# A change to a kernel

A Trainium2 kernel in raw Bass for eight cores. Each change is traced through the code before it is run; then its result is given, and at the end why.

## The inputs

From the reference program:

~~~python
kernel_name = 'mk_recurrent_d1_jaxref_2048_6749d9'
def setup_inputs(seed: int = 0):
    np.random.seed(seed)
    _w = jnp.asarray
    def _L0_attn_setup():
        import jax, jax.numpy as jnp
        import numpy as np
        D_MODEL = 2048
        N_HEADS = 16
        HEAD_DIM = D_MODEL // N_HEADS
        SCALE = HEAD_DIM ** (-0.5)
        key = jax.random.key(seed)
        ks = jax.random.split(key, 9)
        B, L, D = (4, 4096, D_MODEL)
        s = 1.0 / np.sqrt(D)
        inp = {'x': jax.random.normal(ks[0], (B, L, D), dtype=jnp.float32)}
        inp['Wq'] = jax.random.normal(ks[1], (D, D), dtype=jnp.float32) * s
        inp['bq'] = jnp.zeros((D,), dtype=jnp.float32)
        inp['Wk'] = jax.random.normal(ks[2], (D, D), dtype=jnp.float32) * s
        inp['bk'] = jnp.zeros((D,), dtype=jnp.float32)
        inp['Wv'] = jax.random.normal(ks[3], (D, D), dtype=jnp.float32) * s
        inp['bv'] = jnp.zeros((D,), dtype=jnp.float32)
        inp['Wo'] = jax.random.normal(ks[4], (D, D), dtype=jnp.float32) * s
        inp['bo'] = jnp.zeros((D,), dtype=jnp.float32)
        return inp
    _L0_attn_in = _L0_attn_setup()
    def _L0_ffn_setup():
        import jax, jax.numpy as jnp
        import numpy as np
        HIDDEN = 2048
        INTER = 8192
        SCALE = 64.0
        def fwht(x):
            orig_shape = x.shape
            n = orig_shape[-1]
            x = x.reshape(-1, n)
            h = 1
            while h < n:
                x = x.reshape(-1, n // (2 * h), 2, h)
                a, b = (x[:, :, 0, :], x[:, :, 1, :])
                x = jnp.stack([a + b, a - b], axis=2).reshape(-1, n)
                h *= 2
            return (x / jnp.sqrt(jnp.asarray(n, x.dtype))).reshape(orig_shape)
        key = jax.random.key(seed)
        ks = jax.random.split(key, 8)
        inp = jax.random.normal(ks[0], (4, 2048, HIDDEN), dtype=jnp.float32)
        SU_ug = jnp.where(jax.random.bernoulli(ks[1], 0.5, (HIDDEN,)), 1.0, -1.0).astype(jnp.float32)
        SU_dp = jnp.where(jax.random.bernoulli(ks[2], 0.5, (INTER,)), 1.0, -1.0).astype(jnp.float32)
        Wscale_ug = jax.random.uniform(ks[3], (2 * INTER,), jnp.float32, 0.5, 1.5)
        Wscale_dp = jax.random.uniform(ks[4], (HIDDEN,), jnp.float32, 0.5, 1.5)
        W_up = jax.random.normal(ks[5], (INTER, HIDDEN), dtype=jnp.float32) * 0.02
        W_gate = jax.random.normal(ks[6], (INTER, HIDDEN), dtype=jnp.float32) * 0.02
        W_down = jax.random.normal(ks[7], (HIDDEN, INTER), dtype=jnp.float32) * 0.02
        return {'input': inp, 'SU_ug': SU_ug, 'SU_dp': SU_dp, 'Wscale_ug': Wscale_ug, 'Wscale_dp': Wscale_dp, 'W_up': W_up, 'W_gate': W_gate, 'W_down': W_down}
    _L0_ffn_in = _L0_ffn_setup()
    _d = {
        "L0_attn_x": _L0_attn_in["x"],
        "L0_attn_Wq": _L0_attn_in["Wq"],
        "L0_attn_bq": _L0_attn_in["bq"],
        "L0_attn_Wk": _L0_attn_in["Wk"],
        "L0_attn_bk": _L0_attn_in["bk"],
        "L0_attn_Wv": _L0_attn_in["Wv"],
        "L0_attn_bv": _L0_attn_in["bv"],
        "L0_attn_Wo": _L0_attn_in["Wo"],
        "L0_attn_bo": _L0_attn_in["bo"],
        "L0_ffn_SU_ug": _L0_ffn_in["SU_ug"],
        "L0_ffn_SU_dp": _L0_ffn_in["SU_dp"],
        "L0_ffn_Wscale_ug": _L0_ffn_in["Wscale_ug"],
        "L0_ffn_Wscale_dp": _L0_ffn_in["Wscale_dp"],
        "L0_ffn_W_up": _L0_ffn_in["W_up"],
        "L0_ffn_W_gate": _L0_ffn_in["W_gate"],
        "L0_ffn_W_down": _L0_ffn_in["W_down"],
    }
    _x0 = _d["L0_attn_x"]
    _d["L0_attn_x"] = jax.random.normal(jax.random.fold_in(jax.random.key(seed), 1), (8, 2048, 2048), dtype=_x0.dtype)
    del _x0
    return _d
~~~

## The kernel

This version passes the check below. Parts that the changes do not touch are left out, as marked.

~~~python
import numpy as np
import ml_dtypes
from contextlib import ExitStack
import concourse.bass as bass
import concourse.mybir as mybir
from concourse.bass_utils import run_bass_kernel_spmd
F32 = mybir.dt.float32
BF16 = mybir.dt.bfloat16
AF = mybir.ActivationFunctionType
ALU = mybir.AluOpType
T = 2048
D = 2048
II = 8192
SCALE = float(128 ** -0.5)
R2048 = float(1.0 / np.sqrt(2048.0))
R8192 = float(1.0 / np.sqrt(8192.0))
# ... lines 17 to 22 left out
NJ = 128
NQ = 2 * NJ
J_UG, J_WO, J_D = 24, 88, 96
# ... lines 26 to 28 left out
def half_of(n):
    return n % 4 // 2
def last_quad(j):
    return 4 * (j // 2) + 2 + j % 2
def kind(n):
# ... lines 34 to 39 left out
def part(n):
    return (job(n) - J_D) // 8
# ... lines 42 to 46 left out
class Ctr:
    def __init__(self, ctx, nc, name):
        self.h = ctx.enter_context(nc.semaphore(name))
        self.n = 0
    def inc(self, instr, k=1):
        instr.then_inc(self.h, k)
        self.n += k
        return self.n
def side_plan():
# ... lines 56 to 58 left out
        plan[(13 + i // 2, (2, 5)[i % 2])] = ("z2", i)
# ... lines 60 to 66 stand in the diff
        n = 4 * (j // 2) - 3 + 2 * (j % 2)
        for i, (m, s) in enumerate([(n, 0), (n, 1), (n, 2), (n, 3), (n, 5), (n, 6), (n + 1, 0), (n + 1, 1)]):
            plan[(m, s)] = ("s2", 8 * (j - J_D) + i)
# ... lines 70 to 72 left out
SIDE_NO = {PLAN[k]: i for i, k in enumerate(sorted(PLAN))}
def build_program():
    nc = bass.Bass("TRN2", target_bir_lowering=False)
    x_d = nc.dram_tensor("x", [T, D], F32, kind="ExternalInput").ap()
    xT_d = nc.dram_tensor("xT", [D, T], F32, kind="ExternalInput").ap()
    wj_d = nc.dram_tensor("wj", [J_D, 2, 128, 2048], F32, kind="ExternalInput").ap()
    wd_d = nc.dram_tensor("wd", [NJ - J_D, 2, 128, 2048], F32, kind="ExternalInput").ap()
    cols_d = nc.dram_tensor("cols", [128, 288], F32, kind="ExternalInput").ap()
    mats_d = nc.dram_tensor("mats", [128, 512], BF16, kind="ExternalInput").ap()
# ... lines 82 to 91 stand in the diff
        sb = lambda *a: gctx.enter_context(nc.sbuf_tensor(*a))
        sem = lambda name: Ctr(gctx, nc, name)
        bset = sb("bset", [128, 7 * 8192], BF16)
        b5d = bset[:].rearrange("p (b h k t) -> p b h k t", b=7, h=2, k=8)
        wring = [sb(f"wring{i}", [128, 7 * 1024], BF16) for i in range(2)]
        raw = [sb(f"raw{i}", [128, 2048], F32) for i in range(2)]
        stg = sb("stg", [128, 6 * 512], F32)
        mw = [stg[:, i * 512:(i + 1) * 512] for i in range(2)]
        vr = [stg[:, (2 + i) * 512:(3 + i) * 512] for i in range(2)]
        qb = [stg[:, (4 + i) * 512:(5 + i) * 512] for i in range(2)]
        f16 = sb("f16", [128, 4096], F32)
        mats = sb("mats_s", [128, 512], BF16)
        h128b, s2b, identb, k16b = [mats[:, i * 128:(i + 1) * 128] for i in range(4)]
        cols = sb("cols_s", [128, 288], F32)
        bqc, bkc, bvc, boc, suc, dsc = [cols[:, i * 16:(i + 1) * 16] for i in range(6)]
# ... lines 107 to 113 stand in the diff
                xnnat = [x_.enter_context(nc.sbuf_tensor(f"xnnat{i}", [128, D], BF16)) for i in range(2)]
                h128su = x_.enter_context(nc.sbuf_tensor("h128su", [128, 16 * 128], BF16))
                stats = [x_.enter_context(nc.sbuf_tensor(f"stats{i}", [128, 24], F32)) for i in range(2)]
                aggr = [x_.enter_context(nc.sbuf_tensor(f"aggr{i}", [128, 2], F32)) for i in range(2)]
# ... lines 118 to 126 stand in the diff
            sbu = lambda *a: u_.enter_context(nc.sbuf_tensor(*a))
            ut = [sbu(f"ut{i}", [128, 512], BF16) for i in range(4)]
            yst = [sbu(f"yst{i}", [128, 2048], BF16) for i in range(2)]
        with ExitStack() as o_:
# ... lines 131 to 133 left out
            gb = sbo("gb", [128, 512], BF16)
# ... lines 135 to 147 stand in the diff
        s_raw = [sem("raw_0"), sem("raw_1")]; s_ws = sem("ws"); s_wc = sem("wc")
        s_mm = sem("mm"); s_m3 = sem("m3"); s_w = sem("w"); s_v = sem("v"); s_q = sem("q"); s_r = sem("r")
# ... lines 150 to 163 stand in the diff
        PREV_STORES = {n: i // 2 + 1 for i, n in enumerate(m for m in range(2 * J_D, NQ) if part(m) < 3)}
        UQ = {n: i for i, n in enumerate(m for m in range(2 * J_UG, 2 * J_WO) if kind(m) == "u")}
        GQ = {n: i for i, n in enumerate(m for m in range(2 * J_UG, 2 * J_WO) if kind(m) == "g")}
# ... lines 167 to 171 left out
        PLACE = {12: 0, 21: 1, 11: 2, 22: 3}
# ... lines 173 to 190 left out
        def wait_side_free(e, no):
            if no < 2:
                e.wait_ge(s_trE.h, 32)
                return
# ... lines 195 to 204 stand in the diff
        def wait_xn(e, i):
            if on_pool(i):
                e.wait_ge(s_xp.h, i // 4 + 1)
            else:
                e.wait_ge(s_xn.h, i + 1 - (i + 1) // 4)
        def wait_sums(e, j, u):
            e.wait_ge(s_ws.h, 10 * j + 5 * (u + 1))
# ... lines 212 to 231 stand in the diff
                    e.dma_start(xr_d[o, h], b5d[:, b, h].rearrange("p k t -> p (k t)")).then_inc(s_xr.h, 16)
# ... lines 233 to 236 left out
                            zhl[i % 2][:].rearrange("p (b t) -> p b t", b=2)).then_inc(s_zs[i % 2].h, 16)
# ... lines 238 to 244 stand in the diff
                elif (n, s) in PLAN and PLAN[(n, s)][0] == "z2":
                    store_z2(PLAN[(n, s)][1])
            def store_ctx(n, p):
                if n < 0 or kind(n) != "q":
                    return
                i = 4 * QQ[n] + PLACE[p]
# ... lines 251 to 264 stand in the diff
                i = n - 2 * J_WO
                e.wait_ge(s_se.h, 4 * i + 4)
                dst = s_d.rearrange("(g e p) t -> g p e t", e=2, p=128)[p][:, :, h * 1024:(h + 1) * 1024]
                e.dma_start(dst, sst[i % 2][:].rearrange("p (e t) -> p e t", e=2)).then_inc(s_ss[i % 2].h, 16)
            def store_acc(n):
                if part(n) == 0:
                    e.wait_ge(s_c11.h, n + 1)
                    e.wait_ge(s_c22.h, n + 1)
                else:
                    e.wait_ge(s_pa.h, 2 * PACC[n] + 2)
                wait_done(e, 12, n)
                wait_done(e, 21, n)
                e.dma_start(acc_d[n % 16], prev[n % 2]).then_inc(s_pst[n % 2].h, 16)
# ... lines 278 to 286 stand in the diff
                return ap[r * 128:(r + 1) * 128, c * 512:(c + 1) * 512]
            def load_fin(n, t):
                p, o = FINAL[t]
                if fin(n) >= 1:
                    e.wait_ge(s_fo.h, 4 * (fin(n) - 1) + t + 1)
# ... lines 292 to 294 left out
                e.dma_start(xl[:, o:o + 512], place(xT_d, n, p)).then_inc(s_fl[t].h, 16)
                e.dma_start(sl[:, o:o + 512], place(s_d, n, p)).then_inc(s_fl[t].h, 16)
# ... lines 297 to 326 stand in the diff
                store_ctx(n - 1, 11)
                store_ctx(n - 1, 22)
                if n >= 2 and n - 2 in UQ:
                    store_y(n - 2)
                if n >= 1 and kind(n - 1) == "o":
# ... lines 332 to 339 stand in the diff
                    for t in range(4):
                        load_fin(n, t)
                        if fin(n) >= 1:
# ... lines 343 to 346 left out
                store_z(n, 2)
# ... lines 348 to 360 stand in the diff
                store_ctx(n, 12)
                store_ctx(n, 21)
                store_z(n, 4)
# ... lines 364 to 375 stand in the diff
                if j >= NJ:
                    return
                if j < J_D:
                    e.wait_ge(s_raw[u].h, 16 * (j + 1))
                else:
                    e.wait_ge(s_s2e.h, 8 * (j - J_D) + 4 * u + 4)
                for w, a, b, sub in WSUMS:
                    if j >= 2 and u == 0:
                        e.wait_ge(s_mm.h, 7 * last_quad(j - 2) + w + 1)
# ... lines 385 to 405 stand in the diff
            def sums0(m):
                h = m // 4
# ... lines 408 to 425 stand in the diff
            sums0(6)
            sums0(7)
            wsum(1, 0)
            wsum(1, 1)
# ... lines 430 to 443 stand in the diff
                    wsum(nxt + 1, 0)
            accumulate(NQ - 1)
        @blk.tensor
        def _(e):
            def side(n, s):
# ... lines 449 to 452 left out
                dst = ps_s[no % 2]
                wait_side_free(e, no)
                if k == "z1":
                    c, j, b = z1_source(i)
                    if i == 0:
                        e.wait_ge(s_der.h, 2)
# ... lines 459 to 464 left out
                elif k == "z2":
                    e.wait_ge(s_zin.h, 16 * (i + 1))
# ... lines 467 to 471 left out
                else:
                    jd, r = divmod(i, 8)
                    u, b = divmod(r, 4)
                    e.wait_ge(s_wb[u].h, 16 * (jd + 1))
                    s_s2m.inc(e.matmul(dst[:], s2b, wbf[u][:, b * 512:(b + 1) * 512], start=True, stop=True))
            e.wait_ge(s_con.h, 32)
            for i in range(16):
                wait_xn(e, i)
                for f in range(2):
                    if i >= 1:
                        e.wait_ge(s_trE.h, 2 * i + f - 1)
                    for k in range(8):
                        ins = e.transpose(ps_t[f][:, k * 128:(k + 1) * 128],
                                          xnnat[i % 2][:, (8 * f + k) * 128:(8 * f + k + 1) * 128], identb)
                    s_trF.inc(ins)
            for n in range(NQ):
                j, h = job(n), half_of(n)
                for s, (w, b, role, first) in enumerate(STEPS):
                    if h == 0 and s == 0:
                        e.wait_ge(s_wc.h, 4 * (j + 1))
                    elif h == 0 and s >= 2:
                        e.wait_ge(s_ws.h, 10 * j + 5 + s - 1)
# ... lines 494 to 501 stand in the diff
                        e.wait_ge(s_bb.h, 20 * (FIRST_QUAD[n - 2 * h] - 1) + 10 * h + BUILT[s])
                    if s == 0:
                        if n >= 2:
                            e.wait_ge(s_c11.h, n - 1)
                    elif s == 1 and n >= 2:
                        e.wait_ge(s_c22.h, n - 1)
# ... lines 508 to 519 left out
                    for k in range(8):
                        ins = e.matmul(bank(n, role)[:], wring[j % 2][:, w * 1024 + k * 128:w * 1024 + (k + 1) * 128],
# ... lines 522 to 526 left out
        def _(e):
# ... lines 528 to 531 left out
            def epilogue(n, p):
                k = kind(n)
                j = job(n)
                if k in "kq":
                    i = 4 * EQ[n] + PLACE[p]
                    et = 2 * (j // 3) + (p // 10 - 1)
                    wait_result(n, p)
                    if i >= 3:
# ... lines 540 to 542 left out
                        if kind(mq) == "q":
                            e.wait_ge(s_ctx.h, 4 * QQ[mq] + m % 4 + 1)
# ... lines 545 to 550 left out
                elif k == "g":
# ... lines 552 to 554 left out
                    if n - 3 in UQ:
                        e.wait_ge(s_u.h, 4 * UQ[n - 3] + PLACE[p] + 1)
                    else:
                        e.wait_ge(s_ctx.h, 64)
                    dst = f16[:, (p // 10 - 1) * 2048 + c * 512:(p // 10 - 1) * 2048 + (c + 1) * 512]
                    s_sg.inc(e.activation(dst, result(n, p), AF.Silu, bias=0.0, scale=gsc[:, jj:jj + 1]))
                elif k == "o":
                    i = n - 2 * J_WO
                    et = 2 * (j - J_WO) + (p // 10 - 1)
                    wait_result(n, p)
# ... lines 565 to 571 stand in the diff
                    s_se.inc(e.activation(sst[i % 2][:, o:o + 512], result(n, p), AF.Identity,
                                          bias=boc[:, et:et + 1], scale=SCALE))
                elif k == "d" and part(n) == 0 and p in (12, 21):
# ... lines 575 to 579 left out
            def free_prev(n):
                if n - 2 >= 2 * J_D:
                    e.wait_ge(s_pst[n % 2].h, 16 * PREV_STORES[n - 2])
            def final(n, t):
# ... lines 584 to 588 left out
                else:
                    e.wait_ge(s_pa.h, 2 * PACC[n] + (1 if p == 11 else 2))
# ... lines 591 to 593 left out
                et = 2 * (job(n) - (J_D + 24)) + p // 10 - 1
# ... lines 595 to 599 left out
            def load_zin(i):
# ... lines 601 to 606 left out
                e.dma_start(zin[:].rearrange("p (b t) -> p b t", b=2),
                            z1_d[:, s * 128:(s + 1) * 128, c * 512:(c + 1) * 512].rearrange("b p t -> p b t")).then_inc(s_zin.h, 16)
            def evacuate(n, s):
# ... lines 610 to 612 left out
                src = ps_s[SIDE_NO[(k, i)] % 2]
                if k == "z1":
# ... lines 615 to 617 left out
                    s_zhi.inc(e.copy(zhl[i % 2][:, 0:512], src[:]))
                    if i in ZX:
                        load_zx(ZX[i] + 1)
# ... lines 621 to 636 stand in the diff
                    u, b = divmod(r, 4)
                    e.wait_ge(s_s2m.h, i + 1)
                    if b == 0:
                        wait_sums(e, J_D + jd - 1, u)
                    s_s2e.inc(e.copy(raw[u][:, b * 512:(b + 1) * 512], src[:]))
            def wcast(j, u):
# ... lines 643 to 646 left out
                else:
                    e.wait_ge(s_s2e.h, 8 * (j - J_D) + 4 * u + 4)
# ... lines 649 to 665 left out
            e.dma_start(cols[:], cols_d).then_inc(s_con.h, 16)
            e.dma_start(mats[:], mats_d).then_inc(s_con.h, 16)
            root(0)
            for i in range(16):
# ... lines 670 to 684 stand in the diff
            wcast(1, 0)
            wcast(1, 1)
            for n in range(NQ):
                nxt = 2 * (n // 4 + 1)
# ... lines 689 to 725 left out
        def _(e):
# ... lines 727 to 752 left out
            def epilogue(n, p):
                k = kind(n)
                j = job(n)
                half = p // 10 - 1
                c = 2 * half_of(n) + (p % 10 - 1)
                tile = f16[:, half * 2048 + c * 512:half * 2048 + (c + 1) * 512]
                src = result(n, p)
                if p == 11:
                    e.wait_ge(s_c11.h, n + 1)
                elif p == 22:
                    e.wait_ge(s_c22.h, n + 1)
                if k in "kq":
                    i = 4 * EQ[n] + PLACE[p]
                    et = 2 * (j // 3) + half
                    e.wait_ge(s_exp.h, i + 1)
                    b1 = (bk1 if k == "k" else bq1)[:, et:et + 1]
                    dst = tile if k == "k" else re[i % 3][:]
                    s_phi.inc(e.scalar_tensor_tensor(dst, src, b1, re[i % 3][:], op0=ALU.add,
                                                     op1=ALU.max))
                    if k == "q":
# ... lines 773 to 790 stand in the diff
                    e.wait_ge(s_sg.h, 4 * GQ[n - 1] + PLACE[p] + 1)
# ... lines 792 to 813 stand in the diff
                    i = PLAN[(n, s)][1]
                    e.wait_ge(s_zhi.h, i + 1)
                    s_zlo.inc(e.tensor_tensor(zhl[i % 2][:, 512:1024], ps_s[SIDE_NO[("z1", i)] % 2][:],
                                              zhl[i % 2][:, 0:512], op=ALU.subtract))
            def final(n, t):
# ... lines 819 to 823 left out
                e.wait_ge(s_fl[t].h, 32 * (fin(n) + 1))
                e.wait_ge(s_g.h, m + 1)
# ... lines 826 to 847 stand in the diff
                e.wait_ge(s_aggr.h, i + 1)
# ... lines 849 to 851 left out
            def stage2(i):
# ... lines 853 to 856 left out
                s_nm.inc(e.tensor_scalar(lnv[p][:, 3:4], aggr[p][:, 0:1], lnv[p][:, 2:3], -1.0, op0=ALU.mult,
                                         op1=ALU.mult))
            def sums0(m):
                h = m // 4
# ... lines 861 to 899 stand in the diff
                        e.wait_ge(s_pa.h, 2 * PACC[n - 2] + 2)
# ... lines 901 to 909 stand in the diff
                s_q.inc(e.tensor_tensor(qb[n % 2], mw[n % 2], bank(n, 0)[:], op=ALU.subtract))
                final(n - 1, 1)
                build(n, 3)
                e.wait_ge(s_mm.h, 7 * n + 5)
# ... lines 914 to 919 stand in the diff
                e.wait_ge(s_q.h, n + 1)
                if d0 and n - 2 >= 2 * J_D:
                    e.wait_ge(s_pst[n % 2].h, 16 * PREV_STORES[n - 2])
# ... lines 923 to 929 stand in the diff
                e.wait_ge(s_r.h, n + 1)
                s_c22.inc(e.tensor_tensor(prev[n % 2][:, 1536:2048] if d0 else vr[n % 2], bank(n, 3)[:], vr[n % 2],
# ... lines 932 to 971 left out
~~~

## The check

Each version is built for the chip and then run in the instruction-level simulator with its race detector on. The run must end, and the outputs must be finite and agree with the reference within bounds. A version can fail by a data race, a semaphore race, a deadlock, NaN or inf, wrong values, a read of memory that it has not written, or a refusal by the build. The simulator fills memory that was never written with NaN and refuses most reads of bytes that still belong to an earlier tile. The race detector takes semaphore waits and drains, with what follows from them, as order. Queue order serves between TensorE's matmuls and transposes, except in the row-tile case below; on another engine it does not order a compute instruction's write after an earlier compute instruction's read, whatever the distance. It also counts as data races, when nothing orders them, two engines on one PSUM bank and 32-partition quadrant, reads included; two matmuls from different row tiles of one tiling mode into one bank and quadrant; and two Pool instructions in which different Q7 cores both read or both write the same 16 partitions, the cores being counted from each operand's start partition. A wait on an engine's compute instruction covers its earlier compute instructions. Most reads of SBUF or PSUM bytes last written under another tensor's name are refused, padding included.

## Change 1, to the kernel above

~~~diff
--- before.py
+++ after.py
@@ -60,7 +60,7 @@
     h = 0
     for n in range(2 * J_UG, 2 * J_WO):
         if kind(n) == "u":
-            for s in (0, 1, 3, 4):
+            for s in (1, 2, 4, 5):
                 plan[(n + 1, s)] = ("h1", h)
                 h += 1
     for j in range(J_D, NJ):
@@ -82,10 +82,11 @@
     out_d = nc.dram_tensor("out", [D, T], F32, kind="ExternalOutput").ap()
     xr_d = nc.dram_tensor("xr", [2, 2, 128, 4096], BF16, kind="Internal").ap()
     z1_d = nc.dram_tensor("z1", [2, D, T], BF16, kind="Internal").ap()
-    z_d = nc.dram_tensor("z", [D, T], BF16, kind="Internal").ap()
-    ctx_d = nc.dram_tensor("ctx", [D, T], BF16, kind="Internal").ap()
+    z_d = nc.dram_tensor("z", [2, 2, 2, 128, 4096], BF16, kind="Internal").ap()
+    ctx_d = nc.dram_tensor("ctx", [2, 2, 2, 128, 4096], BF16, kind="Internal").ap()
     s_d = nc.dram_tensor("s", [D, T], BF16, kind="Internal").ap()
-    y_d = nc.dram_tensor("y", [II, T], BF16, kind="Internal").ap()
+    y_d = nc.dram_tensor("y", [2, 2, 128, 64 * 512], BF16, kind="Internal").ap()
+    wdb_d = nc.dram_tensor("wdb", [NJ - J_D, 2, 128, 2048], BF16, kind="Internal").ap()
     acc_d = nc.dram_tensor("acc", [16, 128, 2048], F32, kind="Internal").ap()
     gctx = ExitStack()
     with gctx:
@@ -107,7 +108,7 @@
         usc, gsc, sudc = [cols[:, 96 + i * 64:160 + i * 64] for i in range(3)]
         der = sb("der", [128, 80], F32)
         nbq, nbk, bq1, bk1, dss = [der[:, i * 16:(i + 1) * 16] for i in range(5)]
-        ones1 = sb("ones1", [128, 1], F32)
+        ones1 = sb("ones1", [128, 2], BF16)
         with ExitStack() as q_:
             sbq = lambda *a: q_.enter_context(nc.sbuf_tensor(*a))
             with ExitStack() as x_:
@@ -118,9 +119,9 @@
                 lnv = [x_.enter_context(nc.sbuf_tensor(f"lnv{i}", [128, 4], F32)) for i in range(2)]
             re = [sbq(f"re{i}", [128, 512], F32) for i in range(3)]
             zx = sbq("zx", [128, 512], BF16)
-            zout = sbq("zout", [128, 512], BF16)
+            zout = [sbq(f"zout{i}", [128, 512], BF16) for i in range(2)]
             h128su_hold = sbq("h128suh", [128, 2048], BF16)
-            ctxst = [sbq(f"ctxst{i}", [128, 512], BF16) for i in range(3)]
+            ctxst = [sbq(f"ctxst{i}", [128, 512], BF16) for i in range(2)]
             zhl = [sbq(f"zhl{i}", [128, 1024], BF16) for i in range(2)]
             zin = sbq("zin", [128, 1024], BF16)
         with ExitStack() as u_:
@@ -135,13 +136,14 @@
             wbf = [sbo(f"wbf{i}", [128, 2048], BF16) for i in range(2)]
         with ExitStack() as o2_:
             sst = [o2_.enter_context(nc.sbuf_tensor(f"sst{i}", [128, 2048], BF16)) for i in range(2)]
-        xt = [f16[:, 0:2048], f16[:, 2048:4096], stg[:, 0:2048]]
+        xt = [b5d[:, i, 1].rearrange("p k t -> p (k t)").bitcast(F32) for i in range(7)]
+        xt += [(f16[:, 0:2048], f16[:, 2048:4096], stg[:, 0:2048])[i % 3] for i in range(9)]
         prev = [f16[:, i * 2048:(i + 1) * 2048] for i in range(2)]
         ps = [gctx.enter_context(nc.psum_tensor(f"ps{i}", [128, 512], F32)) for i in range(6)]
         with ExitStack() as t_:
             ps_t = [t_.enter_context(nc.psum_tensor(f"ps_t{i}", [128, 1024], BF16)) for i in range(2)]
         ps_s = [gctx.enter_context(nc.psum_tensor(f"ps_s{i}", [128, 512], F32)) for i in range(2)]
-        s_con = sem("con"); s_der = sem("der_"); s_ldx = [sem(f"ldx{i}") for i in range(3)]
+        s_con = sem("con"); s_der = sem("der_"); s_ldx = [sem(f"ldx{i}") for i in range(16)]
         s_stat = sem("stat"); s_aggr = sem("aggr_"); s_vpe = sem("vpe"); s_sd = sem("sd"); s_rs = sem("rs")
         s_nm = sem("nm"); s_xn = sem("xn"); s_xp = sem("xp"); s_trF = sem("trF"); s_trE = sem("trE")
         s_b0 = sem("b0"); s_b2 = sem("b2"); s_b0e = sem("b0e"); s_xr = sem("xr_")
@@ -150,14 +152,14 @@
         s_c11 = sem("c11"); s_c22 = sem("c22")
         s_bl = {(b, h): sem(f"bl{b}_{h}") for b in (0, 1, 5, 6) for h in range(2)}; s_bb = sem("bb")
         s_relu = sem("relu"); s_exp = sem("exp"); s_phi = sem("phi"); s_pv = sem("pv"); s_scan = sem("scan")
-        s_ctx = sem("ctx_"); s_ctxd = [sem(f"ctxd{i}") for i in range(3)]
+        s_ctx = sem("ctx_"); s_ctxd = [sem(f"ctxd{i}") for i in range(2)]
         s_zx = sem("zx_"); s_z1m = sem("z1m"); s_zhi = sem("zhi_"); s_zlo = sem("zlo_")
         s_zs = [sem("zs0"), sem("zs1")]
-        s_zin = sem("zin_"); s_z2m = sem("z2m"); s_zo = sem("zo"); s_zos = sem("zos")
+        s_zin = sem("zin_"); s_z2m = sem("z2m"); s_zo = sem("zo"); s_zos = [sem("zos0"), sem("zos1")]
         s_sg = sem("sg"); s_p0 = sem("p0"); s_pd = sem("pd"); s_u = sem("u"); s_h1 = sem("h1"); s_ye = sem("ye"); s_ys = [sem("ys0"), sem("ys1")]
         s_se = sem("se"); s_ss = [sem("ss0"), sem("ss1")]
-        s_wb = [sem("wb0"), sem("wb1")]; s_s2m = sem("s2m"); s_s2e = sem("s2e")
-        s_pl = [sem("pl0"), sem("pl1")]; s_pst = [sem("pst0"), sem("pst1")]; s_pa = sem("pa")
+        s_wdc = sem("wdc"); s_wb = [sem("wb0"), sem("wb1")]; s_s2m = sem("s2m"); s_s2e = sem("s2e")
+        s_pl = [sem("pl0"), sem("pl1")]; s_pst = [sem("pst0"), sem("pst1")]; s_pt = [[sem(f"pt{i}{t}") for t in range(4)] for i in range(2)]; s_po = [[sem(f"po{i}{t}") for t in range(4)] for i in range(2)]; s_pa = sem("pa")
         s_fl = [sem(f"fl{t}") for t in range(4)]; s_g = sem("g"); s_gm = sem("gm"); s_fo = sem("fo")
         PACC = {n: i for i, n in enumerate(m for m in range(2 * J_D, NQ) if part(m) > 0)}
         PREV_LOADS = {n: i // 2 + 1 for i, n in enumerate(m for m in range(2 * J_D, NQ) if part(m) > 0)}
@@ -195,10 +197,10 @@
             k, i = SIDE[no - 2]
             e.wait_ge({"z1": s_zlo, "z2": s_zo, "h1": s_ye, "s2": s_s2e}[k].h, i + 1)
         def z1_source(i):
-            c, j = divmod(i, 16)
+            c, k = divmod(i, 16)
             if c % 2 == 0:
-                return c, j, (0 if j < 8 else None)
-            return c, j, (None if j < 8 else 1)
+                return c, k // 2 + 8 * (k % 2), (None if k % 2 else 0)
+            return c, k // 2 + 8 * (1 - k % 2), (None if k % 2 else 1)
         ZX = {i: k for k, i in enumerate(i for i in range(64) if z1_source(i)[2] is None)}
         XO = [8 * h + i + 4 * o for h in range(2) for i in range(4) for o in range(2)]
         on_pool = lambda i: i % 4 == 3
@@ -212,20 +214,34 @@
             e.wait_ge(s_wc.h, 4 * j + 2 * u + 2)
         FINAL = ((12, 512), (21, 1024), (11, 0), (22, 1536))
         fin = lambda n: n - 2 * (J_D + 24)
+        def wait_prev(e, n, p):
+            if part(n) < 3:
+                e.wait_ge(s_pl[n % 2].h, 16 * PREV_LOADS[n])
+            else:
+                e.wait_ge(s_pt[n % 2][PLACE[p]].h, 16 * (fin(n) // 2 + 1))
         blk = gctx.enter_context(nc.Block("main"))
         @blk.sync
         def _(e):
             def load_x(i):
-                if i >= 3:
+                if i >= 10:
                     wait_xn(e, i - 3)
                 tt = XO[i]
-                e.dma_start(xt[i % 3], x_d[tt * 128:(tt + 1) * 128, :]).then_inc(s_ldx[i % 3].h, 16)
+                e.dma_start(xt[i], x_d[tt * 128:(tt + 1) * 128, :]).then_inc(s_ldx[i].h, 16)
             def load_raw(j, u):
                 if j >= J_D:
                     return
                 if j >= 1:
                     wait_sums(e, j - 1, u)
                 e.dma_start(raw[u][:], wj_d[j, u]).then_inc(s_raw[u].h, 16)
+            def load_wd(j, u):
+                if not J_D <= j < NJ:
+                    return
+                i = j - J_D
+                if i >= 1:
+                    e.wait_ge(s_s2m.h, 8 * (i - 1) + 4 * u + 4)
+                else:
+                    e.wait_ge(s_wdc.h, 16 * 64)
+                e.dma_start(wbf[u][:], wdb_d[i, u]).then_inc(s_wb[u].h, 16)
             def store_xr(h):
                 e.wait_ge(s_trE.h, 16 * (h + 1))
                 for o, b in enumerate((5, 6)):
@@ -238,7 +254,7 @@
             def store_z2(i):
                 c, s = divmod(i, 16)
                 e.wait_ge(s_zo.h, i + 1)
-                e.dma_start(z_d[s * 128:(s + 1) * 128, c * 512:(c + 1) * 512], zout[:]).then_inc(s_zos.h, 16)
+                e.dma_start(z_d[c // 2, c % 2, s // 8][:, (s % 8) * 512:(s % 8 + 1) * 512], zout[i % 2][:]).then_inc(s_zos[i % 2].h, 16)
             def store_z(n, s):
                 if (n, s) in PLAN and PLAN[(n, s)][0] == "z1":
                     store_z1(PLAN[(n, s)][1])
@@ -251,14 +267,16 @@
                 et = 2 * (job(n) // 3) + (p // 10 - 1)
                 c = 2 * half_of(n) + (p % 10 - 1)
                 e.wait_ge(s_ctx.h, i + 1)
-                e.dma_start(ctx_d[et * 128:(et + 1) * 128, c * 512:(c + 1) * 512],
-                            ctxst[i % 3][:]).then_inc(s_ctxd[i % 3].h, 16)
+                e.dma_start(ctx_d[c // 2, c % 2, et // 8][:, (et % 8) * 512:(et % 8 + 1) * 512],
+                            ctxst[i % 2][:]).then_inc(s_ctxd[i % 2].h, 16)
             def store_y(n):
                 h = half_of(n)
                 p = (job(n) - J_UG) // 2
                 e.wait_ge(s_ye.h, 4 * UQ[n] + 4)
-                dst = y_d.rearrange("(c p e) t -> p c e t", p=32, e=2)[p][:, :, h * 1024:(h + 1) * 1024]
-                e.dma_start(dst, yst[UQ[n] % 2][:].rearrange("p (e t) -> p e t", e=2)).then_inc(s_ys[UQ[n] % 2].h, 16)
+                for k in range(2):
+                    for c in range(2):
+                        dst = y_d[h, c].rearrange("(b j) (k t) -> j k b t", b=2, t=512)[2 * p + k]
+                        e.dma_start(dst, yst[UQ[n] % 2][:, k * 1024 + c * 512:k * 1024 + (c + 1) * 512]).then_inc(s_ys[UQ[n] % 2].h, 16)
             def store_s(n):
                 h = half_of(n)
                 p = job(n) - J_WO
@@ -278,9 +296,13 @@
             def load_acc(n):
                 if part(n - 2) < 3:
                     e.wait_ge(s_pst[n % 2].h, 16 * PREV_STORES[n - 2])
-                else:
-                    e.wait_ge(s_pst[n % 2].h, 16 * 24 + 64 * (fin(n - 2) // 2 + 1))
-                e.dma_start(prev[n % 2], acc_d[n % 16]).then_inc(s_pl[n % 2].h, 16)
+                if part(n) < 3:
+                    e.dma_start(prev[n % 2], acc_d[n % 16]).then_inc(s_pl[n % 2].h, 16)
+                    return
+                for t, (p, o) in enumerate(FINAL):
+                    if part(n - 2) == 3:
+                        e.wait_ge(s_po[n % 2][t].h, 16 * (fin(n - 2) // 2 + 1))
+                    e.dma_start(prev[n % 2][:, o:o + 512], acc_d[n % 16][:, o:o + 512]).then_inc(s_pt[n % 2][t].h, 16)
             def place(ap, n, p):
                 r = 2 * (job(n) - (J_D + 24)) + p // 10 - 1
                 c = 2 * half_of(n) + p % 10 - 1
@@ -297,30 +319,25 @@
             def store_out(n, t):
                 p, o = FINAL[t]
                 e.wait_ge(s_fo.h, 4 * fin(n) + t + 1)
-                e.dma_start(place(out_d, n, p), prev[n % 2][:, o:o + 512]).then_inc(s_pst[n % 2].h, 16)
+                e.dma_start(place(out_d, n, p), prev[n % 2][:, o:o + 512]).then_inc(s_po[n % 2][t].h, 16)
             def load_b(f, h):
                 last = 2 * FIRST[f] - 3 + 2 * h
-                if f == 1:
-                    src = z_d.rearrange("(k p) t -> p k t", p=128)
-                elif f == 2:
-                    src = ctx_d.rearrange("(k p) t -> p k t", p=128)
+                if f <= 2:
+                    src = lambda c, half: (z_d if f == 1 else ctx_d)[h, c, half]
                 else:
-                    src = y_d[(f - 3) * 2048:(f - 2) * 2048, :].rearrange("(k p) t -> p k t", p=128)
+                    src = lambda c, half: y_d[h, c][:, (f - 3) * 8192 + half * 4096:(f - 3) * 8192 + (half + 1) * 4096]
                 for b, half, c, step in ((1, 1, 1, 3), (0, 0, 0, 4), (6, 1, 0, 5), (5, 0, 1, 6)):
                     e.wait_ge(s_mm.h, 7 * last + step + 1)
-                    cc = 2 * h + c
-                    e.dma_start(b5d[:, b, h], src[:, 8 * half:8 * half + 8, cc * 512:(cc + 1) * 512]).then_inc(s_bl[(b, h)].h, 16)
-            for i in range(3):
+                    e.dma_start(b5d[:, b, h].rearrange("p k t -> p (k t)"), src(c, half)).then_inc(s_bl[(b, h)].h, 16)
+            for i in range(16):
                 load_x(i)
-            load_raw(0, 0)
-            load_raw(0, 1)
-            for i in range(3, 16):
-                load_x(i)
-                if i == 7:
-                    load_raw(1, 0)
-                    load_raw(1, 1)
-                if i == 12:
+                if i == 5:
+                    load_raw(0, 0)
+                    load_raw(0, 1)
+                if i == 13:
                     store_xr(0)
+            load_raw(1, 0)
+            load_raw(1, 1)
             store_xr(1)
             for n in range(NQ):
                 nxt = 2 * (n // 4 + 1)
@@ -332,8 +349,12 @@
                     store_s(n - 1)
                 if n >= 1 and kind(n - 1) == "d" and part(n - 1) < 3:
                     store_acc(n - 1)
-                if n % 4 == 1:
+                if n % 4 == 0:
+                    load_wd(nxt, 1)
+                elif n % 4 == 1:
                     load_raw(nxt, 1)
+                elif n % 4 == 2:
+                    load_wd(nxt + 1, 1)
                 elif n % 4 == 3:
                     load_raw(nxt + 1, 0)
                 if kind(n) == "d" and part(n) == 3:
@@ -348,13 +369,14 @@
                 for f in range(1, 7):
                     if n == 2 * FIRST[f] - 3:
                         if f == 1:
-                            e.wait_ge(s_zos.h, 16 * 64)
+                            for i in range(2):
+                                e.wait_ge(s_zos[i].h, 16 * 32)
                         if f == 2:
-                            for i in range(3):
-                                e.wait_ge(s_ctxd[i].h, 16 * len(range(i, 64, 3)))
+                            for i in range(2):
+                                e.wait_ge(s_ctxd[i].h, 16 * 32)
                         if f == 3:
                             for i in range(2):
-                                e.wait_ge(s_ys[i].h, 16 * 32)
+                                e.wait_ge(s_ys[i].h, 64 * 32)
                         load_b(f, 0)
                     if n == 2 * FIRST[f] - 1:
                         load_b(f, 1)
@@ -364,12 +386,16 @@
                 store_z(n, 5)
                 if n % 4 == 0:
                     load_raw(nxt, 0)
+                elif n % 4 == 1:
+                    load_wd(nxt + 1, 0)
                 elif n % 4 == 3:
                     load_raw(nxt + 1, 1)
+                    load_wd(nxt + 2, 0)
             for t in range(4):
                 store_out(NQ - 1, t)
             for i in range(2):
-                e.wait_ge(s_pst[i].h, 16 * 24 + 64 * 8)
+                for t in range(4):
+                    e.wait_ge(s_po[i][t].h, 16 * 8)
         @blk.gpsimd
         def _(e):
             def wsum(j, u):
@@ -385,21 +411,13 @@
                     s_ws.inc(e.tensor_tensor(wring[j % 2][:, w * 1024 + u * 512:w * 1024 + (u + 1) * 512],
                                              raw[u][:, a * 512:(a + 1) * 512], raw[u][:, b * 512:(b + 1) * 512],
                                              op=ALU.subtract if sub else ALU.add))
-            def load_wd(j, u):
-                if not J_D <= j < NJ:
-                    return
-                i = j - J_D
-                if i >= 1:
-                    e.wait_ge(s_s2m.h, 8 * (i - 1) + 4 * u + 4)
-                elif u == 0:
-                    for k in range(2):
-                        e.wait_ge(s_ys[k].h, 16 * 31)
-                e.dma_start(wbf[u][:], wd_d[i, u]).then_inc(s_wb[u].h, 16)
+            def cast_wd(i):
+                e.dma_start(wdb_d[i // 2, i % 2], wd_d[i // 2, i % 2]).then_inc(s_wdc.h, 16)
             def accumulate(n):
                 if n < 0 or kind(n) != "d" or part(n) == 0:
                     return
-                e.wait_ge(s_pl[n % 2].h, 16 * PREV_LOADS[n])
-                for src, done_, o in ((qb, s_c11, 0), (vr, s_c22, 1536)):
+                for p, src, done_, o in ((11, qb, s_c11, 0), (22, vr, s_c22, 1536)):
+                    wait_prev(e, n, p)
                     e.wait_ge(done_.h, n + 1)
                     dst = prev[n % 2][:, o:o + 512]
                     s_pa.inc(e.tensor_tensor(dst, dst, src[n % 2], op=ALU.add))
@@ -408,18 +426,19 @@
                 o = (m % 4) * 128
                 c = lambda b: b5d[:, b, h, :, o:o + 128]
                 e.wait_ge(s_trE.h, 4 * (m + 1))
+                s_b2.inc(e.tensor_tensor(c(4), c(6), c(0), op=ALU.subtract))
                 s_b2.inc(e.tensor_tensor(c(2), c(0), c(1), op=ALU.add))
             s_der.inc(e.memset(ones1[:], 1.0))
             for i in range(16):
-                if i == 1:
+                if i == 6:
                     wsum(0, 0)
-                if i == 2:
+                if i == 8:
                     wsum(0, 1)
                 if on_pool(i):
-                    e.wait_ge(s_ldx[i % 3].h, 16 * (i // 3 + 1))
+                    e.wait_ge(s_ldx[i].h, 16)
                     e.wait_ge(s_nm.h, i + 1)
                     e.wait_ge(s_trF.h, 2 * (i - 1))
-                    s_xp.inc(e.tensor_scalar(xnnat[i % 2][:], xt[i % 3], lnv[i % 2][:, 2:3], lnv[i % 2][:, 3:4],
+                    s_xp.inc(e.tensor_scalar(xnnat[i % 2][:], xt[i], lnv[i % 2][:, 2:3], lnv[i % 2][:, 3:4],
                                              op0=ALU.mult, op1=ALU.add))
                 if i >= 4 and i % 2 == 0:
                     sums0(i // 2 - 2)
@@ -430,14 +449,11 @@
             for n in range(NQ):
                 nxt = 2 * (n // 4 + 1)
                 accumulate(n - 1)
-                if n % 4 == 0:
-                    load_wd(nxt, 0)
-                    load_wd(nxt, 1)
-                    if n >= 4:
-                        wsum(nxt - 1, 1)
+                if 2 * J_UG <= n < 2 * J_WO and n % 2 == 1:
+                    cast_wd((n - 2 * J_UG) // 2)
+                if n % 4 == 0 and n >= 4:
+                    wsum(nxt - 1, 1)
                 elif n % 4 == 2:
-                    load_wd(nxt + 1, 0)
-                    load_wd(nxt + 1, 1)
                     wsum(nxt, 0)
                 elif n % 4 == 3:
                     wsum(nxt, 1)
@@ -494,8 +510,8 @@
                     if n in (0, 2):
                         if s == 0:
                             e.wait_ge(s_b0.h, 4 * (h + 1))
-                        elif s == 2:
-                            e.wait_ge(s_b2.h, 4 * (h + 1))
+                        elif s <= 2:
+                            e.wait_ge(s_b2.h, 8 * (h + 1) + s - 2)
                         elif s >= 5:
                             e.wait_ge(s_b0e.h, 4 * h + 2 * (s - 4))
                     elif n - 2 * h in FIRST_QUAD and s in BUILT:
@@ -565,7 +581,7 @@
                     if i == 0:
                         e.wait_ge(s_h1.h, {12: 254, 21: 255, 11: 256, 22: 256}[p])
                     elif i == 1 and p == 12:
-                        e.wait_ge(s_ys[0].h, 16 * 32)
+                        e.wait_ge(s_ys[0].h, 64 * 32)
                     elif p == 12:
                         e.wait_ge(s_ss[i % 2].h, 16 * (i // 2))
                     o = (p // 10 - 1) * 1024 + (p % 10 - 1) * 512
@@ -621,16 +637,16 @@
                 elif k == "z2":
                     e.wait_ge(s_z2m.h, i + 1)
                     load_zin(i + 1)
-                    if i >= 1:
-                        e.wait_ge(s_zos.h, 16 * i)
-                    s_zo.inc(e.copy(zout[:], src[:]))
+                    if i >= 2:
+                        e.wait_ge(s_zos[i % 2].h, 16 * (i // 2))
+                    s_zo.inc(e.copy(zout[i % 2][:], src[:]))
                 elif k == "h1":
                     m, t = divmod(i, 4)
                     p = (12, 21, 11, 22)[t]
                     o = (p // 10 - 1) * 1024 + (p % 10 - 1) * 512
                     e.wait_ge(s_h1.h, i + 1)
                     if t == 0 and m >= 2:
-                        e.wait_ge(s_ys[m % 2].h, 16 * (m // 2))
+                        e.wait_ge(s_ys[m % 2].h, 64 * (m // 2))
                     s_ye.inc(e.copy(yst[m % 2][:, o:o + 512], src[:]))
                 else:
                     jd, r = divmod(i, 8)
@@ -670,15 +686,15 @@
                 if i + 1 < 16:
                     root(i + 1)
                 if not on_pool(i):
-                    e.wait_ge(s_ldx[i % 3].h, 16 * (i // 3 + 1))
+                    e.wait_ge(s_ldx[i].h, 16)
                     e.wait_ge(s_nm.h, i + 1)
                     if i >= 2:
                         e.wait_ge(s_trF.h, 2 * (i - 1))
-                    s_xn.inc(e.activation(xnnat[i % 2][:], xt[i % 3], AF.Identity, bias=lnv[i % 2][:, 3:4],
+                    s_xn.inc(e.activation(xnnat[i % 2][:], xt[i], AF.Identity, bias=lnv[i % 2][:, 3:4],
                                           scale=lnv[i % 2][:, 2:3]))
                 if i >= 1:
                     transposed(i - 1)
-                if i == 5:
+                if i == 10:
                     wcast(0, 0)
                     wcast(0, 1)
             transposed(15)
@@ -773,18 +789,16 @@
                         m = 4 * QQ[n] + PLACE[p]
                         e.wait_ge(s_phi.h, i + 1)
                         e.wait_ge(s_scan.h, s_scan.n)
-                        if m >= 3:
-                            e.wait_ge(s_ctxd[m % 3].h, 16 * (m // 3))
-                        s_ctx.inc(e.tensor_tensor(ctxst[m % 3][:], re[i % 3][:], tile, op=ALU.mult))
+                        if m >= 2:
+                            e.wait_ge(s_ctxd[m % 2].h, 16 * (m // 2))
+                        s_ctx.inc(e.tensor_tensor(ctxst[m % 2][:], re[i % 3][:], tile, op=ALU.mult))
                 elif k == "v":
                     et = 2 * (j // 3) + half
                     e.wait_ge(s_phi.h, s_phi.n)
                     s_pv.inc(e.scalar_tensor_tensor(tile, src, bvc[:, et:et + 1], tile, op0=ALU.add,
                                                     op1=ALU.mult))
-                    if p != 12:
-                        scan(half, c)
-                    if p == 11:
-                        scan(half, c + 1)
+                    if p in (11, 22):
+                        scan(half, 2 * half_of(n))
                 elif k == "u":
                     i = 4 * UQ[n] + PLACE[p]
                     jj = 2 * ((j - J_UG) // 2) + half
@@ -792,22 +806,22 @@
                     if i >= 4:
                         e.wait_ge(s_h1.h, i - 3)
                     else:
-                        for m in range(3):
-                            e.wait_ge(s_ctxd[m].h, 16 * len(range(m, 64, 3)))
+                        for m in range(2):
+                            e.wait_ge(s_ctxd[m].h, 16 * 32)
                     s_u.inc(e.scalar_tensor_tensor(ut[i % 4][:], src, usc[:, jj:jj + 1], tile, op0=ALU.mult,
                                                    op1=ALU.mult))
                 elif k == "d" and part(n) > 0 and p in (12, 21):
                     o = 512 if p == 12 else 1024
                     dst = prev[n % 2][:, o:o + 512]
-                    e.wait_ge(s_pl[n % 2].h, 16 * PREV_LOADS[n])
+                    wait_prev(e, n, p)
                     s_pd.inc(e.tensor_tensor(dst, dst, src, op=ALU.add))
             def scan(half, c):
                 o = half * 2048 + c * 512
-                tile = f16[:, o:o + 512]
+                tile = f16[:, o:o + 1024]
                 e.wait_ge(s_pv.h, s_pv.n)
                 if c > 0:
                     e.wait_ge(s_scan.h, s_scan.n)
-                s_scan.inc(e.tensor_tensor_scan(tile, ones1[:, 0:1].to_broadcast([128, 512]), tile,
+                s_scan.inc(e.tensor_tensor_scan(tile, ones1[:, 0:1].to_broadcast([128, 1024]), tile,
                                                 0.0 if c == 0 else f16[:, o - 1:o], op0=ALU.mult, op1=ALU.add))
             def z_low(n, s):
                 if (n, s) in PLAN and PLAN[(n, s)][0] == "z1":
@@ -826,22 +840,23 @@
                 s_gm.inc(e.tensor_tensor(s_t, gb[:], s_t, op=ALU.mult))
                 e.wait_ge(s_gm.h, m + 1)
                 s_fo.inc(e.tensor_tensor(prev[n % 2][:, o:o + 512], s_t, xl[:, o:o + 512], op=ALU.add))
-            e.wait_ge(s_con.h, 32)
-            e.tensor_scalar(nbq, bqc, -1.0, None, op0=ALU.mult)
-            e.tensor_scalar(nbk, bkc, -1.0, None, op0=ALU.mult)
-            e.tensor_scalar(bq1, bqc, 1.0, None, op0=ALU.add)
-            e.tensor_scalar(bk1, bkc, 1.0, None, op0=ALU.add)
-            e.tensor_scalar(dss, dsc, R8192, None, op0=ALU.mult)
-            e.tensor_scalar(gsc, gsc, R2048, None, op0=ALU.mult)
-            e.scalar_tensor_tensor(usc, usc, R2048, sudc, op0=ALU.mult, op1=ALU.mult)
-            for j in range(16):
-                ins = e.tensor_scalar(h128su[:, j * 128:(j + 1) * 128], h128b, suc[:, j:j + 1], None, op0=ALU.mult)
-            s_der.inc(ins)
+            def constants():
+                e.wait_ge(s_con.h, 32)
+                e.tensor_scalar(nbq, bqc, -1.0, None, op0=ALU.mult)
+                e.tensor_scalar(nbk, bkc, -1.0, None, op0=ALU.mult)
+                e.tensor_scalar(bq1, bqc, 1.0, None, op0=ALU.add)
+                e.tensor_scalar(bk1, bkc, 1.0, None, op0=ALU.add)
+                e.tensor_scalar(dss, dsc, R8192, None, op0=ALU.mult)
+                e.tensor_scalar(gsc, gsc, R2048, None, op0=ALU.mult)
+                e.scalar_tensor_tensor(usc, usc, R2048, sudc, op0=ALU.mult, op1=ALU.mult)
+                for j in range(16):
+                    ins = e.tensor_scalar(h128su[:, j * 128:(j + 1) * 128], h128b, suc[:, j:j + 1], None, op0=ALU.mult)
+                s_der.inc(ins)
             def stage1(i):
                 p = i % 2
-                e.wait_ge(s_ldx[i % 3].h, 16 * (i // 3 + 1))
+                e.wait_ge(s_ldx[i].h, 16)
                 for q in range(4):
-                    ins = e.bn_stats(stats[p][:, q * 6:(q + 1) * 6], xt[i % 3][:, q * 512:(q + 1) * 512])
+                    ins = e.bn_stats(stats[p][:, q * 6:(q + 1) * 6], xt[i][:, q * 512:(q + 1) * 512])
                 s_stat.inc(ins)
                 e.wait_ge(s_stat.h, i + 1)
                 s_aggr.inc(e.bn_aggr(aggr[p][:], stats[p][:]))
@@ -861,39 +876,41 @@
                 o = (m % 4) * 128
                 c = lambda b: b5d[:, b, h, :, o:o + 128]
                 e.wait_ge(s_trE.h, 4 * (m + 1))
-                e.tensor_tensor(c(3), c(5), c(1), op=ALU.subtract)
-                s_b0.inc(e.tensor_tensor(c(4), c(6), c(0), op=ALU.subtract))
-            def sums0_last(h):
-                f = lambda b, q: b5d[:, b, h, 4 * q:4 * q + 4].rearrange("p k t -> p (k t)")
-                e.wait_ge(s_xr.h, 32 * (h + 1))
-                e.wait_ge(s_b0.h, 4 * (h + 1))
-                for b, a in ((6, 1), (5, 0)):
-                    for q in range(2):
-                        s_b0e.inc(e.tensor_tensor(f(b, q), f(b, q), f(a, q), op=ALU.add))
+                s_b0.inc(e.tensor_tensor(c(3), c(5), c(1), op=ALU.subtract))
+            def sums0_last(h, i):
+                b, a = ((6, 1), (5, 0))[i // 2]
+                f = lambda b: b5d[:, b, h, 4 * (i % 2):4 * (i % 2) + 4].rearrange("p k t -> p (k t)")
+                if i == 0:
+                    e.wait_ge(s_xr.h, 32 * (h + 1))
+                    e.wait_ge(s_b0.h, 4 * (h + 1))
+                    e.wait_ge(s_b2.h, 8 * (h + 1))
+                s_b0e.inc(e.tensor_tensor(f(b), f(b), f(a), op=ALU.add))
             stage1(0)
             for i in range(16):
                 if i + 1 < 16:
                     stage1(i + 1)
                 stage2(i)
+                if i == 4:
+                    constants()
                 if i % 2 == 0 and i >= 4:
                     sums0(i // 2 - 2)
-                if i == 12:
-                    sums0_last(0)
             sums0(6)
             sums0(7)
-            sums0_last(1)
+            for i in range(4):
+                sums0_last(0, i)
             for n in range(NQ):
                 d0 = kind(n) == "d" and part(n) == 0
                 e.wait_ge(s_mm.h, 7 * n + 2)
                 e.wait_ge(s_m3.h, n + 1)
                 s_w.inc(e.tensor_tensor(mw[n % 2], bank(n, 1)[:], mw[n % 2], op=ALU.add))
+                z_low(n, 1)
                 if n >= 1:
                     epilogue(n - 1, 11)
                 build(n, 1)
                 e.wait_ge(s_mm.h, 7 * n + 3)
                 e.wait_ge(s_w.h, n + 1)
                 if n == 0:
-                    wait_xn(e, 14)
+                    wait_xn(e, 15)
                 if n >= 2:
                     wait_done(e, 22, n - 2)
                     if n - 2 in PACC:
@@ -901,9 +918,11 @@
                 s_v.inc(e.tensor_tensor(vr[n % 2], bank(n, 2)[:], mw[n % 2], op=ALU.add))
                 if n >= 1:
                     epilogue(n - 1, 22)
-                z_low(n, 1)
                 final(n - 1, 0)
                 build(n, 2)
+                if n == 1:
+                    for i in range(4):
+                        sums0_last(1, i)
                 e.wait_ge(s_mm.h, 7 * n + 4)
                 if n >= 2:
                     wait_done(e, 11, n - 2)
@@ -914,6 +933,7 @@
                 e.wait_ge(s_v.h, n + 1)
                 s_r.inc(e.tensor_tensor(vr[n % 2], vr[n % 2], bank(n, 1)[:], op=ALU.subtract))
                 epilogue(n, 12)
+                z_low(n, 4)
                 final(n - 1, 2)
                 build(n, 4)
                 e.wait_ge(s_mm.h, 7 * n + 6)
@@ -923,7 +943,6 @@
                 s_c11.inc(e.tensor_tensor(prev[n % 2][:, 0:512] if d0 else qb[n % 2], bank(n, 2)[:], qb[n % 2],
                                           op=ALU.add))
                 epilogue(n, 21)
-                z_low(n, 4)
                 final(n - 1, 3)
                 build(n, 5)
                 e.wait_ge(s_mm.h, 7 * n + 7)
~~~

### Trace

1. Hunks in order.
 - side_plan: h1 steps move from (0,1,3,4) to (1,2,4,5).
 - DRAM: z_d, ctx_d, y_d are re-laid; wdb_d is new.
 - ones1 becomes bf16 [128,2].
 - SBUF: zout becomes two tiles and ctxst goes from three to two, on either side of h128su_hold.
 - xt becomes sixteen views: seven on bset h=1 blocks, nine on f16 and stg.
 - Semaphores: s_ldx 16, s_ctxd 2, s_zos 2, s_wdc, s_pt and s_po.
 - z1_source order alternates; wait_prev is new.
 - Sync: load_x, load_wd, store_z2, store_ctx, store_y, load_acc, store_out, load_b and the startup order.
 - Pool: cast_wd, accumulate, sums0 now with block 4, startup places.
 - TensorE: s_b2 waits. ACT: zout parity, 64-counts on s_ys, s_ldx, wcast place.
 - Vector: ctxst parity, 1024-wide scan, constants() moved to i==4, sums0 and sums0_last, z_low places, wait_xn 15.

2. h1 steps: evacuation order follows SIDE_NO, which is recomputed from PLAN by `sorted(PLAN)`, and four steps per quad still give four h1 pieces. The evacuate calls in the loop are left out. No conflict is visible.

3. xt views. `b5d[:, i, 1]` is 8*512 bf16 = 4096 elements, or 2048 fp32 after bitcast: the right size. Do later writers of h=1 blocks meet xt[0..6] while they are being read? Transposed evacuations reach h=1 at i=8, after trF for tile 8, and TensorE waited in order on xn and xp for tiles 0..8. Each xn waits s_nm, which follows the stats. So reads of xt[0..6] are ordered before. sums0(4) waits trE>=20, later still. Ordered.

4. Reuse of f16 and stg: xt[10] is xt[7]'s memory, and `wait_xn(e, i - 3)` with 7 asks s_xp>=2, tiles 3 and 7. Tile 8 asks s_xn>=7, which is 0,1,2,4,5,6,8. The last stg user is now xt[15]; `wait_xn(e, 15)` and ACT's `transposed(15)` stand before its reuse by vr and mw.

5. sums0: per m Pool makes c(4), then c(2), so eight increments per h. At h=0, step 1 asks 7 (the last c(4)) and step 2 asks 8. sums0_last overwrites blocks 6 and 5 after s_xr, s_b0>=4(h+1) and s_b2>=8(h+1), so Pool's read of c(6) precedes it. The h=1 call at n=1 waits s_xr>=64; store_xr(1) is issued on sync before its loop and needs only trE>=32. No cycle. Half 1 is first used at n=2.

6. Startup order: raw 0 is issued after load_x(5); wsum(0,0) is at i=6 on Pool and wcast(0) at i=10 on ACT. load_raw(1) waits for sums of job 0, which Pool issues at i=6 and i=8. No loop.

7. store_y: four DMAs per tile, each +16, so 64 per tile. Users ask 64*(m//2) and 64*32. load_wd replaces Pool's `s_ys` wait by `s_wdc` 16*64. The first load_wd is at n=187 (nxt+2=96), after sync itself waited s_ys at n=173 for f=3. cast_wd runs for odd n 49..175, giving 64 casts. Counts agree.

8. Scan: the epilogue order is 12, 21, 11, 22; half 0 is complete at 11 and half 1 at 22, so a 1024-wide scan starts after both tiles with `s_pv`. ones1[:,0:1] is written by the Pool memset.

9. load_acc and s_po: out stores give 16 per tile and per n//2, final 16*8 for eight quads per parity. wait_prev uses PLACE for the same order as FINAL. Consistent.

10. Now SBUF placement. Inside q_, the x_ stack first holds xnnat0, xnnat1 (2*4096 B = 0..8192), then h128su (4096 B, 8192..12288). x_ closes, and the following sbq tensors reuse the space. Before: re 3*2048 = 6144, zx 1024 -> 7168, zout 1024 -> 8192, then h128su_hold 8192..12288. That tensor covers exactly h128su, keeping other names off its bytes, and the three ctxst follow at 12288..15360.

11. After: re to 6144, zx to 7168, zout0 7168..8192, zout1 8192..9216, h128su_hold 9216..13312, ctxst 13312..15360. The total is unchanged, but the reservation slid by 1024 B. zout1 now lies on h128su bytes 8192..9216, columns 0..512, which are the blocks j=0..3.

12. Is h128su still live when zout1 is first written? zout1 is written by `s_zo.inc(e.copy(zout[i % 2][:], src[:]))` at z2 i=1, planned at (13, 5). h128su is the SU-scaled matrix that constants() writes under s_der, which TensorE waits on at z1 i==0. The z1 matmul operands are in lines left out, but no other use of h128su fits that wait and the hold.

13. When does z1 end? z_low is printed at steps 1 and 4 of a quad, so two z1 pieces per quad, and 64 pieces need 32 quads. By the end of n=13 at most 28 are done. Hence i=32..63 comes later: i=32 has c=2, k=0, j=0, and k=2..6 give j=1..3. These read h128su blocks that zout1 now holds.

14. Does any line stop it? h128su is written once, in constants(), and never restored. Is it a race first? The ACT copy waits `s_z2m`, so it follows earlier TensorE reads. Two side slots later, wait_side_free waits s_zo. If z1 starts at n=0, pieces 28..31 after (13,5) use j=14, 6, 15, 7, none overwritten. On that start the first hit is i=32 near n=16, ordered after the write. So the read is ordered, of bytes last written under the name zout1.

15. Weighing: steps 2 to 9 close. The overlap of steps 10 to 14 is fixed by allocation and plan, not by schedule. The simulator should refuse the z1 read of h128su, before wrong values could reach an output. A data race on the piece adjacent to the copy is a smaller possibility, should z1's plan start elsewhere. The forecast is a refused read of another tensor's bytes.

Verdict before the run: it reads memory that it has not written, or goes out of bounds (chance of passing: 6 in 100).

### Result

The version read memory that it had not written, or went out of bounds.

~~~text
RuntimeError: Attempt to read data for sbuf tensor h128su (id: 19) accessed memory that's potentially conflicting with
  - zout1 (line 113, 
~~~

## Trying a fix

Steps 10 to 14 found this fault: the message's reader h128su and conflicting zout1 are that pair; the text is cut after "line 113,". The repair must return h128su_hold to exactly h128su's bytes while keeping both zout tiles, so zout1 is allocated behind the hold, where ctxst gave up 1024 bytes.

~~~diff
--- before.py
+++ after.py
@@ -120,6 +120,7 @@
             re = [sbq(f"re{i}", [128, 512], F32) for i in range(3)]
             zx = sbq("zx", [128, 512], BF16)
-            zout = [sbq(f"zout{i}", [128, 512], BF16) for i in range(2)]
+            zout = [sbq("zout0", [128, 512], BF16)]
             h128su_hold = sbq("h128suh", [128, 2048], BF16)
+            zout.append(sbq("zout1", [128, 512], BF16))
             ctxst = [sbq(f"ctxst{i}", [128, 512], BF16) for i in range(2)]
             zhl = [sbq(f"zhl{i}", [128, 1024], BF16) for i in range(2)]
~~~

The tensors before the hold again sum to 8192 bytes, so the hold spans 8192 to 12288, all of h128su. zout1 takes 12288 to 13312 and the two ctxst end at 15360 as before, so the total and later addresses stand. zout1 now covers the old stats, aggr and lnv bytes, whose last readers precede the z2 matmul chain. The larger risk is a second fault in the reordered sums, z1 pieces or wd loads that the refusal hid. Chance of passing: 77 in 100.

The patched version passed the check.

The run confirms the space and the order of the whole change as patched, but tests none of its other hunks alone; it was not run on a chip. The patch cures the fault: the bytes written through `zout1` no longer overlap those of `h128su`. It adds no wait and gives up no part of the change, since `zout` keeps two tiles and `ctxst` two.

## Why change 1 failed

The deciding rule is stack reuse: tensors allocated after `x_` closes take its addresses in order, as the code's `ExitStack` nesting shows. Before the change, the tensors ahead of `h128su_hold` filled exactly the bytes ahead of `h128su`, so the unused hold kept every later name in `q_` off it. On a chip (not run) a z1 matmul, the likely reader, would get z2 output in place of scaled Hadamard blocks, so results would be wrong.

The trace in hindsight. The forecast was right, by the right cause. Steps 10 to 12 decided it, and their totals recount correctly.

Step 7 is right that the first effective `load_wd` is at n=187 (nxt is 94, so nxt+2 is 96), but false at "after sync itself waited s_ys at n=173 for f=3". Sync issues the last `store_y` at n=176 or later, through `store_y(n - 2)`, so a wait at n=173 for all 64 tiles could never be met. 173 is 2*88-3, which fits the `ctx_d` load, f=2. `FIRST` is left out, but with `y_d` likely first used at `J_D` = 96 the f=3 wait stands at n=189, after that `load_wd`. This slip does not touch the forecast.

Step 13 is loose at "k=2..6 give j=1..3": that holds for k=2, 4 and 6 only. By `z1_source`, k=3 and k=5 give j=9 and j=10, whose blocks `zout1` did not cover. The overlap stands without them.

Steps 12 to 14 rested on left-out z1 lines: the operand, the plan's start and the first colliding piece. The message settles that `h128su` is still read after `zout1` is written. It does not settle which piece reads first, and the passing run of the patched version does not either.

To carry over. When a tensor is added or resized ahead of a placeholder that reserves a still-live tensor's bytes in a reused stack, add up the offsets again and check that the placeholder still covers those bytes.
